# A change to a kernel

A Trainium2 kernel in raw Bass for eight cores. Each change is traced through the code before it is run; then its result is given, and at the end why.

## The inputs

From the reference program:

~~~python
kernel_name = 'mk_sandwich_d1_jaxref_1024_ed3015'
def setup_inputs(seed: int = 0):
    np.random.seed(seed)
    _w = jnp.asarray
    def _L0_attn_setup():
        import jax, jax.numpy as jnp
        import numpy as np
        B, L, C = (2, 4096, 1024)
        H, WIN = (16, 128)
        D = C // H
        key = jax.random.key(seed)
        ks = jax.random.split(key, 9)
        s = 0.02
        return {'x': jax.random.normal(ks[0], (B, L, C), jnp.float32), 'wq': jax.random.normal(ks[1], (C, C), jnp.float32) * s, 'bq': jnp.zeros((C,), jnp.float32), 'wk': jax.random.normal(ks[2], (C, C), jnp.float32) * s, 'bk': jnp.zeros((C,), jnp.float32), 'wv': jax.random.normal(ks[3], (C, C), jnp.float32) * s, 'bv': jnp.zeros((C,), jnp.float32), 'wo': jax.random.normal(ks[4], (C, C), jnp.float32) * s, 'bo': jnp.zeros((C,), jnp.float32)}
    _L0_attn_in = _L0_attn_setup()
    def _L0_ffn_setup():
        import jax, jax.numpy as jnp
        import numpy as np
        B, S, D_MODEL, D_HIDDEN = (4, 2048, 1024, 4096)
        def act_quant(x):
            scale = 127.0 / jnp.clip(jnp.max(jnp.abs(x), axis=-1, keepdims=True), 1e-05)
            return jnp.clip(jnp.round(x * scale), -128, 127) / scale
        def weight_quant(w):
            scale = 1.0 / jnp.clip(jnp.mean(jnp.abs(w)), 1e-05)
            return jnp.clip(jnp.round(w * scale), -1, 1) / scale
        def bit_linear(x, w):
            xq = x + jax.lax.stop_gradient(act_quant(x) - x)
            wq = w + jax.lax.stop_gradient(weight_quant(w) - w)
            return jnp.einsum('bsd,hd->bsh', xq, wq)
        def depthwise_conv1d(x_bcl, w, b):
            y = jax.lax.conv_general_dilated(x_bcl, w, window_strides=(1,), padding=[(1, 1)], dimension_numbers=('NCH', 'OIH', 'NCH'), feature_group_count=x_bcl.shape[1])
            return y + b[None, :, None]
        key = jax.random.key(seed)
        ks = jax.random.split(key, 5)
        lim1 = 1.0 / np.sqrt(D_MODEL)
        lim2 = 1.0 / np.sqrt(D_HIDDEN)
        limc = 1.0 / np.sqrt(3.0)
        return {'x': jax.random.normal(ks[0], (B, S, D_MODEL), dtype=jnp.float32), 'w1': jax.random.uniform(ks[1], (D_HIDDEN, D_MODEL), jnp.float32, -lim1, lim1), 'conv_w': jax.random.uniform(ks[2], (D_HIDDEN, 1, 3), jnp.float32, -limc, limc), 'conv_b': jax.random.uniform(ks[3], (D_HIDDEN,), jnp.float32, -limc, limc), 'w2': jax.random.uniform(ks[4], (D_MODEL, D_HIDDEN), jnp.float32, -lim2, lim2)}
    _L0_ffn_in = _L0_ffn_setup()
    _d = {
        "L0_attn_x": _L0_attn_in["x"],
        "L0_attn_wq": _L0_attn_in["wq"],
        "L0_attn_bq": _L0_attn_in["bq"],
        "L0_attn_wk": _L0_attn_in["wk"],
        "L0_attn_bk": _L0_attn_in["bk"],
        "L0_attn_wv": _L0_attn_in["wv"],
        "L0_attn_bv": _L0_attn_in["bv"],
        "L0_attn_wo": _L0_attn_in["wo"],
        "L0_attn_bo": _L0_attn_in["bo"],
        "L0_ffn_w1": _L0_ffn_in["w1"],
        "L0_ffn_conv_w": _L0_ffn_in["conv_w"],
        "L0_ffn_conv_b": _L0_ffn_in["conv_b"],
        "L0_ffn_w2": _L0_ffn_in["w2"],
    }
    _x0 = _d["L0_attn_x"]
    _d["L0_attn_x"] = jax.random.normal(jax.random.fold_in(jax.random.key(seed), 1), (8, 2048, 1024), dtype=_x0.dtype)
    del _x0
    return _d
~~~

## The kernel

This version passes the check below. Parts that the changes do not touch are left out, as marked.

~~~python
import contextlib
import numpy as np
import concourse.bass as bass
import concourse.mybir as mybir
from concourse.bass_utils import run_bass_kernel_spmd
F32 = mybir.dt.float32
BF16 = mybir.dt.bfloat16
I16 = mybir.dt.int16
F8 = mybir.dt.float8e4
AF = mybir.ActivationFunctionType
ALU = mybir.AluOpType
AXX = mybir.AxisListType.X
T = 2048
D = 1024
NT = T // 128
NC = D // 128
H = 16
NJ = 16
DH = 4096
HCH = 32
TS = 256
NS = T // TS
EPS = 1e-5
def build_nc():
    nc = bass.Bass("TRN2", target_bir_lowering=False,
                   detect_race_conditions=False)
    def din(name, shape):
        return nc.dram_tensor(name, shape, F32, kind="ExternalInput").ap()
# ... lines 29 to 41 left out
    dout = nc.dram_tensor("out", [T, D], F32, kind="ExternalOutput").ap()
    dx2 = nc.dram_tensor("x2sp", [T, D], F32, kind="Internal").ap()
    dw1f = nc.dram_tensor("w1f8", [128, NC * DH], F8, kind="Internal").ap()
    dx3t = nc.dram_tensor("x3tsp", [NT, 128, D], BF16, kind="Internal").ap()
    whole = contextlib.ExitStack()
    def sem(name):
        return whole.enter_context(nc.semaphore(name))
    def sems(name, n):
        return [sem(f"{name}{i}") for i in range(n)]
    def sb(st, name, shape, dt, side=None):
        return st.enter_context(nc.sbuf_tensor(name, shape, dt, side=side))
    def ps(st, name, shape, dt):
        return st.enter_context(nc.psum_tensor(name, shape, dt))
# ... lines 55 to 61 left out
    cws = sb(whole, "cws", [128, 3 * HCH], F32)
    mask01 = sb(whole, "sb_mask01", [128, 384], BF16)
    iden = sb(whole, "sb_iden", [128, 128], BF16)
    idenf = sb(whole, "sb_idenf", [128, 128], F32)
    halves = sb(whole, "sb_halves", [128, 2], F32)
    negC = sb(whole, "negC", [128, H], F32)
    mwc = sb(whole, "mwc", [128, 2], F32)
# ... lines 69 to 71 left out
    ones2 = sb(whole, "ones2", [128, 128], F32)
    mh1 = sb(whole, "mh1", [128, 1], F32)
    NP = H // 2
    LEAD = 24
    NU = NP * NJ
    NG = NP * 8
    VLAG = 5
    SA = 12
# ... lines 80 to 89 left out
    VA = [sb(st1, f"VA{j}", [128, H * 65], BF16) for j in range(NJ)]
    VP = sb(st1, "VP", [128, H * 65], BF16)
    QT = [sb(st1, f"QT{i}", [128, T], BF16) for i in range(2)]
    KT = [sb(st1, f"KT{i}", [128, T], BF16) for i in range(2)]
# ... lines 94 to 131 left out
    NW = 96
# ... lines 133 to 141 left out
    def piece_used(e, k):
        if k < SA:
            e.wait_ge(s_wsA, k + 1)
        else:
            e.wait_ge(s_wdv, k - SA + 1)
# ... lines 147 to 164 left out
        kind, i = slots[r - 2]
# ... lines 166 to 171 left out
    def win(j):
        q0, q1 = (j - 1) * 128, (j + 2) * 128
        c0 = max(0, -q0)
        q0r, q1r = max(q0, 0), min(q1, T)
        return q0r, q1r, c0, c0 + (q1r - q0r)
    mbias3 = mbias.ap().rearrange("p (b q) -> p b q", q=128)
    with nc.Block() as blk:
        @blk.sync
        def _(e):
            def x_load(t):
                if t >= 3:
                    e.wait_ge(s_l1a, t - 2)
                e.dma_start(out=xin[t % 3][:], in_=dx[t * 128:(t + 1) * 128, :]
                            ).then_inc(s_xin[t % 3], 16)
            def w_load(k):
                if k >= 4:
                    piece_used(e, k - 4)
                e.dma_start(out=wst[k % 4][:, :], in_=piece(k)).then_inc(s_wld[k % 4], 16)
            x_load(0)
            e.dma_start(out=idenf[:], in_=diden[:, :]).then_inc(s_idf, 16)
            x_load(1)
            x_load(2)
            e.dma_start(out=bvB[:, :], in_=dbv[0:1, :].partition_broadcast(128)).then_inc(s_bv, 16)
            for dst, src in ((bqs, dbq), (bks, dbk), (cbs, dcb), (cws, dcw), (halves, dhalves)):
                e.dma_start(out=dst[:], in_=src[:, :]).then_inc(s_small, 16)
            for t in range(3, NT):
                if t == 4:
                    e.wait_ge(s_wv, 32)
                x_load(t)
            for k in range(SA):
                w_load(k)
            for k in range(SA, 32 + 4):
                w_load(k)
            def sign_store(k):
                e.wait_ge(s_t3, k + 1)
                e.dma_start(out=dw1f[:, (k // 4) * DH + (k % 4) * 1024:(k // 4) * DH + (k % 4 + 1) * 1024],
                            in_=tern8[k % 4][:, :]).then_inc(s_tst[k % 4], 16)
            for k in range(36, NW):
                w_load(k)
                if k >= 40 and k % 2 == 0:
                    sign_store((k - 40) // 2)
            for k in range(28, 32):
                sign_store(k)
            for i in range(4):
                e.wait_ge(s_tst[i], 16 * 8)
# ... lines 217 to 384 left out
        def _(e):
            def wqk_load(p):
                for name, dst in (("wq", wqs), ("wk", wks)):
                    if p >= 2:
                        e.wait_ge(s_qk, 8 * (p - 2) + 8)
                    e.dma_start(out=dst[p % 2].ap().rearrange("p (i c) -> p i c", i=NC),
                                in_=dw[name].rearrange("(i p) c -> p i c", p=128)[:, :, p * 128:(p + 1) * 128]
                                ).then_inc(s_wqk[p % 2], 16)
            def rstd(t):
                e.wait_ge(s_l1v, t + 1)
                e.tensor_tensor(rs1[t % 2][:, :], ve1[t % 2][:, :], mh1[:, :], ALU.pow).then_inc(s_l1r, 1)
            for i in range(2):
                e.dma_start(out=wvs.ap().rearrange("p (i c) -> p i c", i=NC)[:, 4 * i:4 * i + 4, :],
                            in_=dw["wv"].rearrange("(i p) c -> p i c", p=128)[:, 4 * i:4 * i + 4, :]
                            ).then_inc(s_wv, 16)
            e.wait_ge(s_ones, 1)
            rstd(0)
            rstd(1)
            e.dma_start(out=mask01[:], in_=dmask[:, :]).then_inc(s_mask, 16)
            for t in range(2, NT):
                rstd(t)
                if t == 2:
                    wqk_load(0)
                if t == 4:
                    wqk_load(1)
                if t >= 6:
                    for j in (2 * t - 12, 2 * t - 11):
                        if j < NJ:
                            e.memset(VA[j].ap().rearrange("p (h c) -> p h c", c=65)[:, :, 64:65], 1.0)
            e.memset(VP[:, :], 0.0).then_inc(s_vones, 1)
            e.wait_ge(s_vmm, 32)
            for i in range(2):
                e.dma_start(out=wvs.ap().rearrange("p (i c) -> p i c", i=NC)[:, 4 * i:4 * i + 4, :],
                            in_=dw["wo"].rearrange("(i p) c -> p i c", p=128)[:, 4 * i:4 * i + 4, :]
                            ).then_inc(s_wo, 16)
            for p in range(2, NP):
                wqk_load(p)
            e.wait_ge(s_wo, 32)
# ... lines 423 to 425 left out
            def ownwait(ins):
                nonlocal nv
                ins.then_inc(s_v, 1)
                nv += 1
                e.wait_ge(s_v, nv)
# ... lines 431 to 607 left out
    with nc.Block() as blk:
        @blk.gpsimd
        def _(e):
            e.wait_ge(s_o1, 1)
            for t in range(NT + 1):
                if t < NT:
                    e.wait_ge(s_oaggr, t + 1)
                    e.tensor_tensor(rsA[t % 2][:, :], veA[t % 2][:, :], mh4[:, :], ALU.pow
                                    ).then_inc(s_orr, 1)
                if t >= 1:
                    e.wait_ge(s_x2agg, t)
                    e.tensor_tensor(rsB[(t - 1) % 3][:, :], veB[(t - 1) % 3][:, :], mh4[:, :], ALU.pow
                                    ).then_inc(s_x2rr, 1)
                if t < NT:
                    e.wait_ge(s_y, t + 1)
                    e.wait_ge(s_xre[t % 3], 16 * (t // 3 + 1))
                    if t >= 3:
                        e.wait_ge(s_xc, t - 2)
                        e.wait_ge(s_x2st[t % 3], 16 * (t // 3))
                    e.tensor_tensor(x2f[t % 3][:, :], yat[t % 2][:, :], xre[t % 3][:, :], ALU.add
                                    ).then_inc(s_x2, 1)
                    e.tensor_tensor(dgv[:, 6 * t:6 * t + 6, :], iden6, cw3[:, 6 * t:6 * t + 6, :],
                                    ALU.mult).then_inc(s_dg, 1)
        @blk.sync
        def _(e):
            def x3_store(t):
                e.wait_ge(s_x3ev, t + 1)
                e.dma_start(out=dx3t[t, :, :], in_=x3st[t % 2][:, :]).then_inc(s_x3st[t % 2], 16)
            def x2_store(t):
                e.wait_ge(s_x2, t + 1)
                e.dma_start(out=dx2[t * 128:(t + 1) * 128, :], in_=x2f[t % 3][:, :]
                            ).then_inc(s_x2st[t % 3], 16)
            def x3_load(s):
                for i in range(2):
                    t = 2 * s + i
                    e.wait_ge(s_x3st[t % 2], 16 * (t // 2 + 1))
                    e.dma_start(out=x3w[s].ap().rearrange("p (c n) -> p c n", n=260)[
                                    :, :, 2 + i * 128:2 + (i + 1) * 128],
                                in_=dx3t[t, :, :].rearrange("p (c n) -> p c n", n=128)
                                ).then_inc(s_x3l[s], 16)
            e.dma_start(out=bo2[:, :], in_=dbo[0:1, :].partition_broadcast(2)).then_inc(s_bo, 16)
            for t in range(NT + 3):
                if t < NT:
                    if t >= 3:
                        e.wait_ge(s_x2, t - 2)
                    e.dma_start(out=xre[t % 3][:], in_=dx[t * 128:(t + 1) * 128, :]
                                ).then_inc(s_xre[t % 3], 16)
                if t < 8:
                    e.dma_start(out=w1r[:, t * DH:(t + 1) * DH], in_=dw1f[:, t * DH:(t + 1) * DH]
                                ).then_inc(s_w1, 16)
                if 2 <= t < NT + 2:
                    x2_store(t - 2)
                if t >= 3:
                    x3_store(t - 3)
                if t in (10, 12):
                    x3_load((t - 10) // 2)
            for i in range(2):
                e.wait_ge(s_x3st[i], 16 * (NT // 2))
            for i in range(3):
                e.wait_ge(s_x2st[i], 16 * ((NT - i + 2) // 3))
        @blk.tensor
        def _(e):
            def o_transpose(t):
                if t >= 2:
                    e.wait_ge(s_oev, t - 1)
                for c in range(NC):
                    ins = e.transpose(ptrO[t % 2][:, c * 128:(c + 1) * 128],
                                      B2[t][:, c * 128:(c + 1) * 128], iden[:])
                ins.then_inc(s_otr, 1)
            def x3_transpose(t):
                e.wait_ge(s_x3q, t + 1)
                if t >= 2:
                    e.wait_ge(s_x3ev, t - 1)
                for c in range(NC):
                    ins = e.transpose(ptrX[t % 2][:, c * 128:(c + 1) * 128],
                                      x3q[t % 2][:, c * 128:(c + 1) * 128], iden[:])
                ins.then_inc(s_x3tr, 1)
            o_transpose(0)
            for t in range(NT + 3):
                if t + 1 < NT:
                    o_transpose(t + 1)
                if t < NT:
                    e.wait_ge(s_oev, t + 1)
                    for ofs in range(2):
                        if t >= 2:
                            e.wait_ge(s_y, t - 1)
                        po = po4[2 * (t % 2) + ofs]
                        for c in range(NC):
                            e.matmul(po[:, :], aT[t % 2][:, c * 128:(c + 1) * 128],
                                     wvs[:, c * D + ofs * 512:c * D + (ofs + 1) * 512],
                                     start=(c == 0), stop=False)
                        if t == 0:
                            e.wait_ge(s_brow, 1)
                        ins = e.matmul(po[:, :], ones1[:, :], borow[:, ofs * 512:(ofs + 1) * 512],
                                       start=False, stop=True)
                    ins.then_inc(s_pomm, 1)
                if t >= 3:
                    x3_transpose(t - 3)
        @blk.scalar
        def _(e):
            def o_evac(t):
                e.wait_ge(s_otr, t + 1)
                if t >= 2:
                    e.wait_ge(s_pomm, t - 1)
                e.copy(aT[t % 2][:, :], ptrO[t % 2][:, :]).then_inc(s_oev, 1)
            o_evac(0)
            for t in range(NT + 3):
                if t + 1 < NT:
                    o_evac(t + 1)
                if 1 <= t <= NT:
# ... lines 718 to 720 left out
                    e.activation(out=xcn[(t - 1) % 2][:, :], in_=x2f[(t - 1) % 3][:, :], func=AF.Identity,
                                 bias=agB[(t - 1) % 3][:, 0:1], scale=-1.0).then_inc(s_xc, 1)
                if t < NT:
                    e.wait_ge(s_onb, t + 1)
# ... lines 725 to 731 left out
                if 2 <= t < NT + 2:
# ... lines 733 to 735 left out
                    e.activation(out=x3q[t % 2][:, :], in_=q16[t % 2][:, :], func=AF.Identity, bias=0.0,
                                 scale=dqs[t % 2][:, :]).then_inc(s_x3q, 1)
                if t >= 3:
                    e.wait_ge(s_x3tr, t - 2)
# ... lines 740 to 746 left out
        def _(e):
            nonlocal nv
            def ownwait(ins):
                nonlocal nv
                ins.then_inc(s_v, 1)
                nv += 1
                e.wait_ge(s_v, nv)
            def o_stats(t):
# ... lines 755 to 758 left out
                e.tensor_scalar(out=veA[t % 2][:, :], in0=agA[t % 2][:, 1:2], scalar1=EPS, scalar2=None,
                                op0=ALU.add).then_inc(s_oaggr, 1)
            def x2_stats(t):
                e.wait_ge(s_x2, t + 1)
# ... lines 763 to 765 left out
                e.tensor_scalar(out=veB[t % 3][:, :], in0=agB[t % 3][:, 1:2], scalar1=EPS, scalar2=None,
                                op0=ALU.add).then_inc(s_x2agg, 1)
            def o_bias(t):
                e.wait_ge(s_orr, t + 1)
                e.tensor_scalar(out=nbA[t % 2][:, :], in0=agA[t % 2][:, 0:1], scalar1=-1.0,
                                scalar2=rsA[t % 2][:, :], op0=ALU.mult, op1=ALU.mult).then_inc(s_onb, 1)
            def x3_quant(t):
                e.wait_ge(s_xc, t + 1)
                ownwait(e.reduce_max(amx1[:, :], xcn[t % 2][:, :], axis=AXX, apply_absolute_value=True))
                e.wait_ge(s_x2rr, t + 1)
                ownwait(e.tensor_scalar(out=amx1[:, :], in0=amx1[:, :], scalar1=rsB[t % 3][:, :],
# ... lines 777 to 786 left out
                e.tensor_tensor(q16[t % 2][:, :], xcn[t % 2][:, :], qsc[:, 0:1].to_broadcast([128, D]),
                                ALU.mult).then_inc(s_q16, 1)
            e.memset(mh4[:, :], -0.5)
            e.memset(ones1[:, :], 1.0).then_inc(s_o1, 1)
            e.wait_ge(s_bo, 16)
            ownwait(e.tensor_copy(bohi[:, :], bo2[:, :]))
            ownwait(e.tensor_tensor(bolo[:, :], bo2[:, :], bohi[:, :], ALU.subtract))
            ownwait(e.tensor_scalar(out=bo2[:, :], in0=bohi[:, :], scalar1=idenf[0:2, 0:1], scalar2=None,
                                    op0=ALU.mult))
            e.scalar_tensor_tensor(out=borow[:, :], in0=bolo[:, :], scalar=idenf[0:2, 1:2], in1=bo2[:, :],
                                   op0=ALU.mult, op1=ALU.add).then_inc(s_brow, 1)
            for t in range(NT + 2):
                if t < NT:
# ... lines 800 to 806 left out
    st4.close()
    bwo.close()
    st5 = contextlib.ExitStack()
    Ab = [sb(st5, f"Ab_{i}", [128, 258], BF16) for i in range(4)]
    Hs = sb(st5, "Hs", [128, HCH * TS], F32)
    Hi = [sb(st5, f"Hi_{i}", [128, 4 * TS], I16) for i in range(3)]
    H2q = [sb(st5, f"H2q_{i}", [128, HCH * TS], BF16) for i in range(2)]
    apar = sb(st5, "apar", [128, 5 * TS], F32)
    amx = sb(st5, "amx", [128, TS], F32)
    vmx = sb(st5, "vmx", [128, 2], F32)
    vrc = sb(st5, "vrc", [128, 2], F32)
    dgr = sb(st5, "dgr", [128, TS], F32)
    sxB = sb(st5, "sxB", [128, TS], F32)
    sg = [sb(st5, f"sg_{i}", [128, 2], F32) for i in range(2)]
    sg2 = [sb(st5, f"sg2_{i}", [128, 2], F32) for i in range(2)]
    st24 = sb(st5, "st24", [128, 24], F32)
    ag4 = sb(st5, "ag4", [128, 4], F32)
    vae = sb(st5, "vae", [128, 2], F32)
    mhalf = sb(st5, "mhalf", [128, 2], F32)
    rsq = sb(st5, "rsq", [128, 2], F32)
    rrn = sb(st5, "rrn", [128, 2], F32)
    nbn = sb(st5, "nbn", [128, 2], F32)
    x4b = [sb(st5, f"x4b_{i}", [128, D], F32) for i in range(2)]
    x2re = [sb(st5, f"x2re_{i}", [128, D], F32) for i in range(2)]
    pA = [ps(st5, f"pA_{i}", [128, 512], F32) for i in range(2)]
    pC = [ps(st5, f"pC_{i}", [128, 512], F32) for i in range(2)]
    pM = [ps(st5, f"pM_{i}", [128, 512], F32) for i in range(4)]
    s_x2l = sems("s_x2l", 2)
    s_out = sems("s_out", 2)
# ... lines 836 to 840 left out
     s_pmst, s_vae, s_rsq, s_x2n, s_x4) = (sem(n) for n in (
         "s_amm", "s_aev", "s_cmm", "s_silu", "s_amx", "s_vtr", "s_dgr", "s_bc", "s_sxB",
         "s_hi", "s_h2q", "s_mm2", "s_pmst", "s_vae", "s_rsq", "s_x2n", "s_x4"))
    Hpnc = Hs.ap().rearrange("p (c n) -> p n c", c=HCH)
    NCK = NS * HCH
    sxB4 = sxB.ap().rearrange("p (a q) -> p a q", a=1).to_broadcast([128, 4, TS])
    def dg(k, c):
        return diag[:, (c * 3 + k) * 128:(c * 3 + k + 1) * 128]
    with nc.Block() as blk:
        @blk.sync
        def _(e):
            def x3_load(s):
# ... lines 853 to 887 left out
            for i in range(2):
                e.wait_ge(s_out[i], 16 * NS)
        @blk.tensor
        def _(e):
            def a_chunk(n):
                s, h = n // HCH, n % HCH
                if h == 0:
                    e.wait_ge(s_x3l[s % 2], 32 * (s // 2 + 1))
                    e.wait_ge(s_xhl, s + 1)
                if n >= 2:
                    e.wait_ge(s_aev, n - 1)
                for d in range(NC):
                    ins = e.matmul(pA[n % 2][:, 0:258],
                                   w1r[:, d * DH + h * 128:d * DH + (h + 1) * 128],
                                   x3w[s % 2][:, d * 260 + 1:d * 260 + 259],
                                   start=(d == 0), stop=(d == NC - 1))
                ins.then_inc(s_amm, 1)
            def conv_chunk(n):
                h = n % HCH
                e.wait_ge(s_aev, n + 1)
                if n >= 2:
                    e.wait_ge(s_silu, n - 1)
                if n >= HCH and h == 0:
                    e.wait_ge(s_dgr, n // HCH)
                if n >= HCH and h == 1:
                    e.wait_ge(s_sxB, n // HCH)
                for k in range(3):
                    ins = e.matmul(pC[n % 2][:, 0:TS], dg(k, h),
                                   Ab[n % 4][:, k:k + TS], start=(k == 0), stop=(k == 2))
                ins.then_inc(s_cmm, 1)
            def scale_transposes(s):
                e.wait_ge(s_amx, s + 1)
                e.transpose(pC[0][:, 0:128], amx[:, 0:128], idenf[:])
                e.transpose(pC[0][:, 128:256], amx[:, 128:256], idenf[:]).then_inc(s_vtr, 1)
            def scale_broadcast(s):
                e.wait_ge(s_dgr, s + 1)
                e.matmul(pC[1][:, 0:TS], ones2[:, :], dgr[:, :], start=True, stop=True
                         ).then_inc(s_bc, 1)
            def mm2_chunk(sm, i, h):
                if h % 4 == 0:
                    e.wait_ge(s_h2q, sm * 8 + h // 4 + 1)
                if sm == 0 and i == 0:
                    e.wait_ge(s_w2t, h + 1)
                for ofs in range(2):
                    if h == 0 and sm >= 1:
                        e.wait_ge(s_x4, 4 * (sm - 1) + i * 2 + ofs + 1)
                    ins = e.matmul(
                        pM[i * 2 + ofs][:, :],
                        H2q[sm % 2][:, h * TS + i * 128:h * TS + (i + 1) * 128],
                        w2r[:, h * D + ofs * 512:h * D + (ofs + 1) * 512],
                        start=(h == 0), stop=(h == HCH - 1))
                if h == HCH - 1:
                    ins.then_inc(s_mm2, 1)
# ... lines 941 to 944 left out
            for s in range(NS):
                for h in range(HCH):
                    n = s * HCH + h
                    if n + 2 < NCK:
                        a_chunk(n + 2)
                    conv_chunk(n)
                if s == 0:
                    scale_transposes(0)
                    scale_broadcast(0)
                else:
                    for i in range(2):
                        for h in range(HCH):
                            mm2_chunk(s - 1, i, h)
                            if i == 0 and h == 15:
                                scale_transposes(s)
                            if i == 0 and h == 27:
                                scale_broadcast(s)
            for i in range(2):
                for h in range(HCH):
                    mm2_chunk(NS - 1, i, h)
        @blk.scalar
        def _(e):
            def a_evac(n):
                e.wait_ge(s_amm, n + 1)
                if n >= 4:
                    e.wait_ge(s_cmm, n - 3)
                e.copy(Ab[n % 4][:, :], pA[n % 2][:, 0:258]).then_inc(s_aev, 1)
            a_evac(0)
            a_evac(1)
            for n in range(NCK):
                s, h = n // HCH, n % HCH
                if n + 2 < NCK:
                    a_evac(n + 2)
                e.wait_ge(s_cmm, n + 1)
                if s >= 1:
                    e.wait_ge(s_hi, (s - 1) * 8 + h // 4 + 1)
                e.activation(out=Hs[:, h * TS:(h + 1) * TS],
                             in_=pC[n % 2][:, 0:TS], func=AF.Silu,
                             bias=cbs[:, h:h + 1], scale=mwc[:, 0:1]).then_inc(s_silu, 1)
        @blk.gpsimd
        def _(e):
            def halo_cols(s):
                xw = x3w[s % 2].ap().rearrange("p (c n) -> p n c", n=260)
                if s >= 2:
                    e.wait_ge(s_amm, (s - 1) * HCH)
                if s == 0:
                    e.memset(xw[:, 1, :], 0.0)
                else:
                    e.tensor_copy(xw[:, 1, :], xhr[:, 2 * s - 1, 1, :])
                if s == NS - 1:
                    e.memset(xw[:, 258, :], 0.0).then_inc(s_xhl, 1)
                else:
                    e.tensor_copy(xw[:, 258, :], xhr[:, 2 * s + 2, 0, :]).then_inc(s_xhl, 1)
            halo_cols(0)
            halo_cols(1)
            for sm in range(NS):
                if sm + 2 < NS:
                    halo_cols(sm + 2)
                for i in range(2):
                    e.wait_ge(s_vae, 2 * sm + i + 1)
                    e.tensor_tensor(rsq[:, i:i + 1], vae[:, i:i + 1], mhalf[:, i:i + 1], ALU.pow
                                    ).then_inc(s_rsq, 1)
        @blk.vector
        def _(e):
            nonlocal nv
            def ownwait(ins):
                nonlocal nv
                ins.then_inc(s_v, 1)
                nv += 1
                e.wait_ge(s_v, nv)
            def row_stats(sm, i):
                e.wait_ge(s_mm2, 2 * sm + i + 1)
                for ofs in range(2):
                    k = i * 2 + ofs
                    ins = e.bn_stats(st24[:, k * 6:(k + 1) * 6], pM[k][:, :])
                ownwait(ins)
                ownwait(e.bn_aggr(ag4[:, 2 * i:2 * i + 2], st24[:, 12 * i:12 * i + 12]))
                e.tensor_scalar(out=vae[:, i:i + 1], in0=ag4[:, 2 * i + 1:2 * i + 2],
                                scalar1=sg2[sm % 2][:, i:i + 1], scalar2=EPS, op0=ALU.mult,
                                op1=ALU.add).then_inc(s_vae, 1)
            def row_out(sm, i):
                e.wait_ge(s_rsq, 2 * sm + i + 1)
                ownwait(e.tensor_tensor(rrn[:, i:i + 1], rsq[:, i:i + 1], sg[sm % 2][:, i:i + 1], ALU.mult))
                ownwait(e.tensor_scalar(out=nbn[:, i:i + 1], in0=ag4[:, 2 * i:2 * i + 1], scalar1=-1.0,
                                        scalar2=rrn[:, i:i + 1], op0=ALU.mult, op1=ALU.mult))
                e.wait_ge(s_x2l[i], 16 * (sm + 1))
                e.tensor_scalar(out=x2re[i][:, :], in0=x2re[i][:, :], scalar1=nbn[:, i:i + 1],
                                scalar2=None, op0=ALU.add).then_inc(s_x2n, 1)
                e.wait_ge(s_x2n, 2 * sm + i + 1)
                if sm >= 1:
                    e.wait_ge(s_out[i], 16 * sm)
                for ofs in range(2):
                    e.scalar_tensor_tensor(
                        out=x4b[i][:, ofs * 512:(ofs + 1) * 512], in0=pM[i * 2 + ofs][:, :],
                        scalar=rrn[:, i:i + 1], in1=x2re[i][:, ofs * 512:(ofs + 1) * 512],
                        op0=ALU.mult, op1=ALU.add).then_inc(s_x4, 1)
            def out_rows(sm):
                row_stats(sm, 0)
                if sm < NS - 2:
                    row_stats(sm, 1)
                    row_out(sm, 0)
                else:
                    row_out(sm, 0)
                    row_stats(sm, 1)
                row_out(sm, 1)
            def quant_round(g):
                e.wait_ge(s_hi, g + 1)
                if g >= 16:
                    e.wait_ge(s_mm2, 2 * (g // 8 - 1))
                e.tensor_copy(H2q[(g // 8) % 2][:, (g % 8) * 4 * TS:(g % 8 + 1) * 4 * TS],
                              Hi[g % 3][:, :]).then_inc(s_h2q, 1)
            def w2_signs():
                for k0 in range(0, HCH, 2):
                    for k in (k0, k0 + 1):
                        e.wait_ge(s_w2ld[k % 4], 16 * (k // 4 + 1))
                        if k >= 2:
                            e.wait_ge(s_w2t, k - 1)
                        e.tensor_scalar(out=t16f[k % 2][:, :], in0=wst4[k % 4][:, :],
                                        scalar1=swc[:, 1:2], scalar2=None, op0=ALU.mult
                                        ).then_inc(s_w2r, 1)
                        yield
                    for k in (k0, k0 + 1):
                        e.wait_ge(s_w2r, k + 1)
                        e.tensor_scalar(out=w2r[:, k * D:(k + 1) * D], in0=t16f[k % 2][:, :],
                                        scalar1=1.0, scalar2=-1.0, op0=ALU.min, op1=ALU.max,
                                        saturate=False).then_inc(s_w2t, 1)
                        yield
            e.memset(mhalf[:, :], -0.5)
            signs = w2_signs()
            for s in range(NS):
                for g, (c0, c1) in enumerate(((0, 8), (8, 16), (16, 24), (24, 30), (30, 32))):
                    if g == 4:
                        ownwait(e.tensor_tensor(apar[:, 0:512], apar[:, 0:512], apar[:, 512:1024],
                                                ALU.max))
                        ownwait(e.tensor_tensor(apar[:, 0:256], apar[:, 0:256], apar[:, 256:512],
                                                ALU.max))
                    if s < 2 and g < 4:
                        for _ in range(8):
                            next(signs, None)
                    e.wait_ge(s_silu, s * HCH + c1)
                    ownwait(e.reduce_max(apar[:, g * TS:(g + 1) * TS], Hpnc[:, :, c0:c1], axis=AXX,
                                         apply_absolute_value=True))
                if s >= 1:
                    e.wait_ge(s_vtr, s)
                e.tensor_tensor(amx[:, :], apar[:, 0:256], apar[:, 1024:1280], ALU.max
                                ).then_inc(s_amx, 1)
                e.wait_ge(s_vtr, s + 1)
                ownwait(e.reduce_max(vmx[:, :], pC[0].ap().rearrange("p (a q) -> p a q", q=128)[:, 0:2, :],
                                     axis=AXX))
                ownwait(e.tensor_scalar(out=vmx[:, :], in0=vmx[:, :], scalar1=1e-5, scalar2=None,
                                        op0=ALU.max))
                ownwait(e.reciprocal(vrc[:, :], vmx[:, :]))
                if s >= 1:
                    e.wait_ge(s_bc, s)
                e.tensor_scalar(out=dgr[:, 0:128], in0=idenf[:, :], scalar1=vrc[:, 0:1],
                                scalar2=127.0, op0=ALU.mult, op1=ALU.mult)
                e.tensor_scalar(out=dgr[:, 128:256], in0=idenf[:, :], scalar1=vrc[:, 1:2],
                                scalar2=127.0, op0=ALU.mult, op1=ALU.mult).then_inc(s_dgr, 1)
                ownwait(e.tensor_scalar(out=sg[s % 2][:, :], in0=vmx[:, :], scalar1=mwc[:, 1:2],
                                        scalar2=1.0 / 127.0, op0=ALU.mult, op1=ALU.mult))
                e.tensor_tensor(sg2[s % 2][:, :], sg[s % 2][:, :], sg[s % 2][:, :], ALU.mult)
                e.wait_ge(s_bc, s + 1)
                e.tensor_copy(sxB[:, :], pC[1][:, 0:TS]).then_inc(s_sxB, 1)
                e.wait_ge(s_sxB, s + 1)
                for g in range(8 * s, 8 * s + 8):
                    if g >= 3:
                        e.wait_ge(s_h2q, g - 2)
                    e.tensor_tensor(Hi[g % 3].ap().rearrange("p (a q) -> p a q", q=TS)[:, :, :],
                                    Hs[:, (g % 8) * 4 * TS:(g % 8 + 1) * 4 * TS].rearrange(
                                        "p (a q) -> p a q", q=TS), sxB4, ALU.mult
                                    ).then_inc(s_hi, 1)
                    if g % 8 >= 1:
                        quant_round(g - 1)
                quant_round(8 * s + 7)
                if s == 1:
                    for _ in signs:
                        pass
                    e.wait_ge(s_w2t, HCH)
                if s >= 1:
                    out_rows(s - 1)
            out_rows(NS - 1)
    st5.close()
    ffnw.close()
    b2.close()
    whole.close()
    return nc
_NC_CACHE = {}
def _get_nc():
    key = "nc"
    if key not in _NC_CACHE:
        _NC_CACHE[key] = build_nc()
    return _NC_CACHE[key]
def kernel(L0_attn_x, L0_attn_wq, L0_attn_bq, L0_attn_wk, L0_attn_bk,
# ... lines 1138 to 1140 left out
    B = x.shape[0]
# ... lines 1142 to 1169 left out
~~~

## The check

Each version is built for the chip and then run in the instruction-level simulator with its race detector on. The run must end, and the outputs must be finite and agree with the reference within bounds. A version can fail by a data race, a semaphore race, a deadlock, NaN or inf, wrong values, a read of memory that it has not written, or a refusal by the build. The simulator fills memory that was never written with NaN and refuses most reads of bytes that still belong to an earlier tile. The race detector takes semaphore waits and drains, with what follows from them, as order. Queue order serves between TensorE's matmuls and transposes, except in the row-tile case below; on another engine it does not order a compute instruction's write after an earlier compute instruction's read, whatever the distance. It also counts as data races, when nothing orders them, two engines on one PSUM bank and 32-partition quadrant, reads included; two matmuls from different row tiles of one tiling mode into one bank and quadrant; and two Pool instructions in which different Q7 cores both read or both write the same 16 partitions, the cores being counted from each operand's start partition. A wait on an engine's compute instruction covers its earlier compute instructions. Most reads of SBUF or PSUM bytes last written under another tensor's name are refused, padding included.

## Change 1, to the kernel above

~~~diff
--- before.py
+++ after.py
@@ -1,4 +1,5 @@
 import contextlib
+import itertools
 import numpy as np
 import concourse.bass as bass
 import concourse.mybir as mybir
@@ -21,6 +22,7 @@
 TS = 256
 NS = T // TS
 EPS = 1e-5
+RMAGIC = 12582912.0
 def build_nc():
     nc = bass.Bass("TRN2", target_bir_lowering=False,
                    detect_race_conditions=False)
@@ -807,18 +809,18 @@
     st4.close()
     bwo.close()
     st5 = contextlib.ExitStack()
-    Ab = [sb(st5, f"Ab_{i}", [128, 258], BF16) for i in range(4)]
+    RA = 12
+    Ab = [sb(st5, f"Ab_{i}", [128, 258], BF16) for i in range(RA)]
     Hs = sb(st5, "Hs", [128, HCH * TS], F32)
-    Hi = [sb(st5, f"Hi_{i}", [128, 4 * TS], I16) for i in range(3)]
     H2q = [sb(st5, f"H2q_{i}", [128, HCH * TS], BF16) for i in range(2)]
-    apar = sb(st5, "apar", [128, 5 * TS], F32)
+    apar = sb(st5, "apar", [128, 4 * TS], F32)
     amx = sb(st5, "amx", [128, TS], F32)
     vmx = sb(st5, "vmx", [128, 2], F32)
     vrc = sb(st5, "vrc", [128, 2], F32)
     dgr = sb(st5, "dgr", [128, TS], F32)
     sxB = sb(st5, "sxB", [128, TS], F32)
-    sg = [sb(st5, f"sg_{i}", [128, 2], F32) for i in range(2)]
-    sg2 = [sb(st5, f"sg2_{i}", [128, 2], F32) for i in range(2)]
+    sg = [sb(st5, f"sg_{i}", [128, 2], F32) for i in range(3)]
+    sg2 = [sb(st5, f"sg2_{i}", [128, 2], F32) for i in range(3)]
     st24 = sb(st5, "st24", [128, 24], F32)
     ag4 = sb(st5, "ag4", [128, 4], F32)
     vae = sb(st5, "vae", [128, 2], F32)
@@ -828,8 +830,8 @@
     nbn = sb(st5, "nbn", [128, 2], F32)
     x4b = [sb(st5, f"x4b_{i}", [128, D], F32) for i in range(2)]
     x2re = [sb(st5, f"x2re_{i}", [128, D], F32) for i in range(2)]
-    pA = [ps(st5, f"pA_{i}", [128, 512], F32) for i in range(2)]
-    pC = [ps(st5, f"pC_{i}", [128, 512], F32) for i in range(2)]
+    pA = [ps(st5, f"pA_{i}", [128, 512], F32) for i in range(3)]
+    pC = ps(st5, "pC", [128, 512], F32)
     pM = [ps(st5, f"pM_{i}", [128, 512], F32) for i in range(4)]
     s_x2l = sems("s_x2l", 2)
     s_out = sems("s_out", 2)
@@ -841,11 +843,39 @@
      s_pmst, s_vae, s_rsq, s_x2n, s_x4) = (sem(n) for n in (
          "s_amm", "s_aev", "s_cmm", "s_silu", "s_amx", "s_vtr", "s_dgr", "s_bc", "s_sxB",
          "s_hi", "s_h2q", "s_mm2", "s_pmst", "s_vae", "s_rsq", "s_x2n", "s_x4"))
+    s_cvd = sem("s_cvd")
     Hpnc = Hs.ap().rearrange("p (c n) -> p n c", c=HCH)
     NCK = NS * HCH
     sxB4 = sxB.ap().rearrange("p (a q) -> p a q", a=1).to_broadcast([128, 4, TS])
     def dg(k, c):
         return diag[:, (c * 3 + k) * 128:(c * 3 + k + 1) * 128]
+    def on_pe(n):
+        return n < 2 * HCH or n % 4 == 0
+    pe_count = list(itertools.accumulate(int(on_pe(n)) for n in range(NCK)))
+    def act_order(s):
+        order, todo = [], []
+        for h in range(HCH):
+            order.append(("A", h))
+            if h >= 2 and on_pe(s * HCH + h - 2):
+                order.append(("S", h - 2))
+            if not on_pe(s * HCH + h):
+                todo.append(h)
+            if h >= 8 and h % 2 == 1 and todo:
+                order.append(("S", todo.pop(0)))
+        for h in (HCH - 2, HCH - 1):
+            if on_pe(s * HCH + h):
+                order.append(("S", h))
+        return order + [("S", h) for h in todo]
+    silu_at = [[h for k, h in act_order(s) if k == "S"] for s in range(NS)]
+    def conv_done(e, n):
+        if on_pe(n):
+            e.wait_ge(s_cmm, pe_count[n])
+        else:
+            e.wait_ge(s_cvd, n + 1 - pe_count[n])
+    def silu_done(e, s, hs):
+        e.wait_ge(s_silu, s * HCH + max(silu_at[s].index(h) for h in hs) + 1)
+    def tap(k, h):
+        return cws[:, 3 * h + k:3 * h + k + 1]
     with nc.Block() as blk:
         @blk.sync
         def _(e):
@@ -894,34 +924,33 @@
                 if h == 0:
                     e.wait_ge(s_x3l[s % 2], 32 * (s // 2 + 1))
                     e.wait_ge(s_xhl, s + 1)
-                if n >= 2:
-                    e.wait_ge(s_aev, n - 1)
+                if n >= 3:
+                    e.wait_ge(s_aev, n - 2)
                 for d in range(NC):
-                    ins = e.matmul(pA[n % 2][:, 0:258],
+                    ins = e.matmul(pA[n % 3][:, 0:258],
                                    w1r[:, d * DH + h * 128:d * DH + (h + 1) * 128],
                                    x3w[s % 2][:, d * 260 + 1:d * 260 + 259],
                                    start=(d == 0), stop=(d == NC - 1))
                 ins.then_inc(s_amm, 1)
             def conv_chunk(n):
-                h = n % HCH
+                sl, h = n // HCH, n % HCH
                 e.wait_ge(s_aev, n + 1)
-                if n >= 2:
-                    e.wait_ge(s_silu, n - 1)
-                if n >= HCH and h == 0:
-                    e.wait_ge(s_dgr, n // HCH)
-                if n >= HCH and h == 1:
-                    e.wait_ge(s_sxB, n // HCH)
+                before = [c for c in range(h) if on_pe(sl * HCH + c)]
+                if before:
+                    silu_done(e, sl, before[-1:])
+                elif sl >= 1:
+                    e.wait_ge(s_sxB, sl)
                 for k in range(3):
-                    ins = e.matmul(pC[n % 2][:, 0:TS], dg(k, h),
-                                   Ab[n % 4][:, k:k + TS], start=(k == 0), stop=(k == 2))
+                    ins = e.matmul(pC[:, 0:TS], dg(k, h),
+                                   Ab[n % RA][:, k:k + TS], start=(k == 0), stop=(k == 2))
                 ins.then_inc(s_cmm, 1)
             def scale_transposes(s):
                 e.wait_ge(s_amx, s + 1)
-                e.transpose(pC[0][:, 0:128], amx[:, 0:128], idenf[:])
-                e.transpose(pC[0][:, 128:256], amx[:, 128:256], idenf[:]).then_inc(s_vtr, 1)
+                e.transpose(pC[:, 0:128], amx[:, 0:128], idenf[:])
+                e.transpose(pC[:, 128:256], amx[:, 128:256], idenf[:]).then_inc(s_vtr, 1)
             def scale_broadcast(s):
                 e.wait_ge(s_dgr, s + 1)
-                e.matmul(pC[1][:, 0:TS], ones2[:, :], dgr[:, :], start=True, stop=True
+                e.matmul(pC[:, 256:512], ones2[:, :], dgr[:, :], start=True, stop=True
                          ).then_inc(s_bc, 1)
             def mm2_chunk(sm, i, h):
                 if h % 4 == 0:
@@ -947,17 +976,18 @@
                     n = s * HCH + h
                     if n + 2 < NCK:
                         a_chunk(n + 2)
-                    conv_chunk(n)
-                if s == 0:
-                    scale_transposes(0)
-                    scale_broadcast(0)
-                else:
+                    if n == HCH:
+                        scale_transposes(0)
+                        scale_broadcast(0)
+                    if on_pe(n):
+                        conv_chunk(n)
+                if s >= 1:
                     for i in range(2):
                         for h in range(HCH):
                             mm2_chunk(s - 1, i, h)
-                            if i == 0 and h == 15:
+                            if i == 0 and h == 31:
                                 scale_transposes(s)
-                            if i == 0 and h == 27:
+                            if i == 1 and h == 8:
                                 scale_broadcast(s)
             for i in range(2):
                 for h in range(HCH):
@@ -965,22 +995,30 @@
         @blk.scalar
         def _(e):
             def a_evac(n):
+                sl, h = n // HCH, n % HCH
                 e.wait_ge(s_amm, n + 1)
-                if n >= 4:
-                    e.wait_ge(s_cmm, n - 3)
-                e.copy(Ab[n % 4][:, :], pA[n % 2][:, 0:258]).then_inc(s_aev, 1)
-            a_evac(0)
-            a_evac(1)
-            for n in range(NCK):
-                s, h = n // HCH, n % HCH
-                if n + 2 < NCK:
-                    a_evac(n + 2)
-                e.wait_ge(s_cmm, n + 1)
-                if s >= 1:
-                    e.wait_ge(s_hi, (s - 1) * 8 + h // 4 + 1)
-                e.activation(out=Hs[:, h * TS:(h + 1) * TS],
-                             in_=pC[n % 2][:, 0:TS], func=AF.Silu,
+                if n >= RA:
+                    conv_done(e, n - RA)
+                ins = e.copy(Ab[n % RA][:, :], pA[n % 3][:, 0:258])
+                if not on_pe(n):
+                    e.wait_ge(s_h2q, (sl - 1) * 8 + h // 4 + 1)
+                    ins = e.activation(out=Hs[:, h * TS:(h + 1) * TS], in_=pA[n % 3][:, 1:1 + TS],
+                                       func=AF.Identity, bias=0.0, scale=tap(1, h))
+                ins.then_inc(s_aev, 1)
+            def silu(n):
+                sl, h = n // HCH, n % HCH
+                hx = Hs[:, h * TS:(h + 1) * TS]
+                conv_done(e, n)
+                if on_pe(n) and sl >= 1:
+                    e.wait_ge(s_h2q, (sl - 1) * 8 + h // 4 + 1)
+                e.activation(out=hx, in_=pC[:, 0:TS] if on_pe(n) else hx, func=AF.Silu,
                              bias=cbs[:, h:h + 1], scale=mwc[:, 0:1]).then_inc(s_silu, 1)
+            for s in range(NS):
+                for kind, h in act_order(s):
+                    if kind == "A":
+                        a_evac(s * HCH + h)
+                    else:
+                        silu(s * HCH + h)
         @blk.gpsimd
         def _(e):
             def halo_cols(s):
@@ -997,13 +1035,27 @@
                     e.tensor_copy(xw[:, 258, :], xhr[:, 2 * s + 2, 0, :]).then_inc(s_xhl, 1)
             halo_cols(0)
             halo_cols(1)
-            for sm in range(NS):
-                if sm + 2 < NS:
-                    halo_cols(sm + 2)
-                for i in range(2):
-                    e.wait_ge(s_vae, 2 * sm + i + 1)
-                    e.tensor_tensor(rsq[:, i:i + 1], vae[:, i:i + 1], mhalf[:, i:i + 1], ALU.pow
-                                    ).then_inc(s_rsq, 1)
+            def row_power(sm, i):
+                e.wait_ge(s_vae, 2 * sm + i + 1)
+                e.tensor_tensor(rsq[:, i:i + 1], vae[:, i:i + 1], mhalf[:, i:i + 1], ALU.pow
+                                ).then_inc(s_rsq, 1)
+            def quant_scale(g):
+                e.wait_ge(s_sxB, g // 8 + 1)
+                hx = Hs[:, (g % 8) * 4 * TS:(g % 8 + 1) * 4 * TS].rearrange("p (a q) -> p a q", q=TS)
+                e.tensor_tensor(hx, hx, sxB4, ALU.mult).then_inc(s_hi, 1)
+            for s in range(NS):
+                if s >= 1:
+                    row_power(s - 1, 0)
+                for g in range(8 * s, 8 * s + 3):
+                    quant_scale(g)
+                if s >= 1:
+                    row_power(s - 1, 1)
+                for g in range(8 * s + 3, 8 * s + 8):
+                    quant_scale(g)
+                if s + 2 < NS:
+                    halo_cols(s + 2)
+            row_power(NS - 1, 0)
+            row_power(NS - 1, 1)
         @blk.vector
         def _(e):
             nonlocal nv
@@ -1020,11 +1072,11 @@
                 ownwait(ins)
                 ownwait(e.bn_aggr(ag4[:, 2 * i:2 * i + 2], st24[:, 12 * i:12 * i + 12]))
                 e.tensor_scalar(out=vae[:, i:i + 1], in0=ag4[:, 2 * i + 1:2 * i + 2],
-                                scalar1=sg2[sm % 2][:, i:i + 1], scalar2=EPS, op0=ALU.mult,
+                                scalar1=sg2[sm % 3][:, i:i + 1], scalar2=EPS, op0=ALU.mult,
                                 op1=ALU.add).then_inc(s_vae, 1)
             def row_out(sm, i):
                 e.wait_ge(s_rsq, 2 * sm + i + 1)
-                ownwait(e.tensor_tensor(rrn[:, i:i + 1], rsq[:, i:i + 1], sg[sm % 2][:, i:i + 1], ALU.mult))
+                ownwait(e.tensor_tensor(rrn[:, i:i + 1], rsq[:, i:i + 1], sg[sm % 3][:, i:i + 1], ALU.mult))
                 ownwait(e.tensor_scalar(out=nbn[:, i:i + 1], in0=ag4[:, 2 * i:2 * i + 1], scalar1=-1.0,
                                         scalar2=rrn[:, i:i + 1], op0=ALU.mult, op1=ALU.mult))
                 e.wait_ge(s_x2l[i], 16 * (sm + 1))
@@ -1038,21 +1090,21 @@
                         out=x4b[i][:, ofs * 512:(ofs + 1) * 512], in0=pM[i * 2 + ofs][:, :],
                         scalar=rrn[:, i:i + 1], in1=x2re[i][:, ofs * 512:(ofs + 1) * 512],
                         op0=ALU.mult, op1=ALU.add).then_inc(s_x4, 1)
-            def out_rows(sm):
-                row_stats(sm, 0)
-                if sm < NS - 2:
-                    row_stats(sm, 1)
-                    row_out(sm, 0)
-                else:
-                    row_out(sm, 0)
-                    row_stats(sm, 1)
-                row_out(sm, 1)
+            def conv(n):
+                h = n % HCH
+                hx = Hs[:, h * TS:(h + 1) * TS]
+                e.wait_ge(s_aev, n + 1)
+                ownwait(e.scalar_tensor_tensor(out=hx, in0=Ab[n % RA][:, 0:TS], scalar=tap(0, h),
+                                               in1=hx, op0=ALU.mult, op1=ALU.add))
+                e.scalar_tensor_tensor(out=hx, in0=Ab[n % RA][:, 2:2 + TS], scalar=tap(2, h),
+                                       in1=hx, op0=ALU.mult, op1=ALU.add).then_inc(s_cvd, 1)
             def quant_round(g):
                 e.wait_ge(s_hi, g + 1)
                 if g >= 16:
                     e.wait_ge(s_mm2, 2 * (g // 8 - 1))
-                e.tensor_copy(H2q[(g // 8) % 2][:, (g % 8) * 4 * TS:(g % 8 + 1) * 4 * TS],
-                              Hi[g % 3][:, :]).then_inc(s_h2q, 1)
+                e.tensor_scalar(out=H2q[(g // 8) % 2][:, (g % 8) * 4 * TS:(g % 8 + 1) * 4 * TS],
+                                in0=Hs[:, (g % 8) * 4 * TS:(g % 8 + 1) * 4 * TS], scalar1=RMAGIC,
+                                scalar2=-RMAGIC, op0=ALU.add, op1=ALU.add).then_inc(s_h2q, 1)
             def w2_signs():
                 for k0 in range(0, HCH, 2):
                     for k in (k0, k0 + 1):
@@ -1070,26 +1122,49 @@
                                         saturate=False).then_inc(s_w2t, 1)
                         yield
             e.memset(mhalf[:, :], -0.5)
+            def absmax(s, g):
+                silu_done(e, s, range(8 * g, 8 * g + 8))
+                ownwait(e.reduce_max(apar[:, g * TS:(g + 1) * TS], Hpnc[:, :, 8 * g:8 * g + 8], axis=AXX,
+                                     apply_absolute_value=True))
             signs = w2_signs()
             for s in range(NS):
-                for g, (c0, c1) in enumerate(((0, 8), (8, 16), (16, 24), (24, 30), (30, 32))):
-                    if g == 4:
-                        ownwait(e.tensor_tensor(apar[:, 0:512], apar[:, 0:512], apar[:, 512:1024],
-                                                ALU.max))
-                        ownwait(e.tensor_tensor(apar[:, 0:256], apar[:, 0:256], apar[:, 256:512],
-                                                ALU.max))
-                    if s < 2 and g < 4:
-                        for _ in range(8):
+                convs = [s * HCH + h for h in range(HCH) if not on_pe(s * HCH + h)]
+                if s >= 1:
+                    for g in range(8 * s - 8, 8 * s - 5):
+                        quant_round(g)
+                if s >= 2:
+                    row_stats(s - 2, 1)
+                for k, n in enumerate(convs):
+                    conv(n)
+                    if s >= 1 and k >= 1 and k % 2 == 1 and 3 + k // 2 < 8:
+                        quant_round(8 * s - 5 + k // 2)
+                    if k == 5:
+                        row_out(s - 2, 1)
+                    if n % HCH == 15:
+                        absmax(s, 0)
+                    if n % HCH == 23:
+                        absmax(s, 1)
+                if convs:
+                    absmax(s, 2)
+                else:
+                    for g in range(3):
+                        for _ in range(11):
                             next(signs, None)
-                    e.wait_ge(s_silu, s * HCH + c1)
-                    ownwait(e.reduce_max(apar[:, g * TS:(g + 1) * TS], Hpnc[:, :, c0:c1], axis=AXX,
-                                         apply_absolute_value=True))
+                        absmax(s, g)
+                if s >= 1 and not convs:
+                    for g in range(8 * s - 5, 8 * s):
+                        quant_round(g)
+                ownwait(e.tensor_tensor(apar[:, 0:256], apar[:, 0:256], apar[:, 256:512], ALU.max))
+                ownwait(e.tensor_tensor(apar[:, 0:256], apar[:, 0:256], apar[:, 512:768], ALU.max))
+                absmax(s, 3)
                 if s >= 1:
                     e.wait_ge(s_vtr, s)
-                e.tensor_tensor(amx[:, :], apar[:, 0:256], apar[:, 1024:1280], ALU.max
+                e.tensor_tensor(amx[:, :], apar[:, 0:256], apar[:, 768:1024], ALU.max
                                 ).then_inc(s_amx, 1)
+                if s >= 1:
+                    row_stats(s - 1, 0)
                 e.wait_ge(s_vtr, s + 1)
-                ownwait(e.reduce_max(vmx[:, :], pC[0].ap().rearrange("p (a q) -> p a q", q=128)[:, 0:2, :],
+                ownwait(e.reduce_max(vmx[:, :], pC.ap().rearrange("p (a q) -> p a q", q=128)[:, 0:2, :],
                                      axis=AXX))
                 ownwait(e.tensor_scalar(out=vmx[:, :], in0=vmx[:, :], scalar1=1e-5, scalar2=None,
                                         op0=ALU.max))
@@ -1100,29 +1175,26 @@
                                 scalar2=127.0, op0=ALU.mult, op1=ALU.mult)
                 e.tensor_scalar(out=dgr[:, 128:256], in0=idenf[:, :], scalar1=vrc[:, 1:2],
                                 scalar2=127.0, op0=ALU.mult, op1=ALU.mult).then_inc(s_dgr, 1)
-                ownwait(e.tensor_scalar(out=sg[s % 2][:, :], in0=vmx[:, :], scalar1=mwc[:, 1:2],
+                ownwait(e.tensor_scalar(out=sg[s % 3][:, :], in0=vmx[:, :], scalar1=mwc[:, 1:2],
                                         scalar2=1.0 / 127.0, op0=ALU.mult, op1=ALU.mult))
-                e.tensor_tensor(sg2[s % 2][:, :], sg[s % 2][:, :], sg[s % 2][:, :], ALU.mult)
+                e.tensor_tensor(sg2[s % 3][:, :], sg[s % 3][:, :], sg[s % 3][:, :], ALU.mult)
                 e.wait_ge(s_bc, s + 1)
-                e.tensor_copy(sxB[:, :], pC[1][:, 0:TS]).then_inc(s_sxB, 1)
-                e.wait_ge(s_sxB, s + 1)
-                for g in range(8 * s, 8 * s + 8):
-                    if g >= 3:
-                        e.wait_ge(s_h2q, g - 2)
-                    e.tensor_tensor(Hi[g % 3].ap().rearrange("p (a q) -> p a q", q=TS)[:, :, :],
-                                    Hs[:, (g % 8) * 4 * TS:(g % 8 + 1) * 4 * TS].rearrange(
-                                        "p (a q) -> p a q", q=TS), sxB4, ALU.mult
-                                    ).then_inc(s_hi, 1)
-                    if g % 8 >= 1:
-                        quant_round(g - 1)
-                quant_round(8 * s + 7)
+                if s >= 1:
+                    e.wait_ge(s_hi, 8 * s)
+                e.tensor_copy(sxB[:, :], pC[:, 256:512]).then_inc(s_sxB, 1)
                 if s == 1:
                     for _ in signs:
                         pass
                     e.wait_ge(s_w2t, HCH)
                 if s >= 1:
-                    out_rows(s - 1)
-            out_rows(NS - 1)
+                    row_out(s - 1, 0)
+            for g in range(8 * NS - 8, 8 * NS):
+                quant_round(g)
+            row_stats(NS - 2, 1)
+            row_out(NS - 2, 1)
+            for i in range(2):
+                row_stats(NS - 1, i)
+                row_out(NS - 1, i)
     st5.close()
     ffnw.close()
     b2.close()
~~~

### Trace

1. The hunks, in order.
 - `itertools` and `RMAGIC` are added.
 - `Ab` grows from 4 to 12 slots (`RA`). `Hi` goes, `apar` shrinks to 4 blocks, and `sg`/`sg2` become three deep.
 - `pA` becomes three banks and `pC` a single bank.
 - `s_cvd`, `on_pe`, `pe_count`, `act_order`, `silu_at`, `conv_done`, `silu_done` and `tap` are new.
 - TensorE: `a_chunk` uses `n % 3`; `conv_chunk` uses the one `pC` and new waits; `scale_broadcast` writes columns 256:512; the scale work of slice 0 moves to n = 32, later ones inside the mm2 loops.
 - ScalarE: `a_evac` may also write a centre tap into `Hs`; `silu` waits on `s_h2q` instead of `s_hi`.
 - Pool: `quant_scale` multiplies `Hs` in place and increments `s_hi`; `row_power` is split out.
 - VectorE: `conv` is new, `quant_round` reads `Hs` with the magic constant, and the main loop is reordered, with rounds of slice s-1 inside slice s.

2. Space. Per partition, `Ab` adds 8 × 516 = 4128 bytes and `sg`/`sg2` add 16. `Hi` releases 3 × 2048 = 6144 and `apar` 1024, so SBUF use falls. PSUM holds 3 + 1 + 4 = 8 banks, the Trainium skill's PSUM page giving 8 per partition. It fits.

3. `pA` and `Ab` reuse. `a_chunk(3)` waits `s_aev` ≥ 1, the evacuation of chunk 0, the previous holder of bank 0. `a_chunk(34)` waits ≥ 32, covering chunk 31 in bank 1. `a_evac(12)` calls `conv_done(e, 0)`, that is `s_cmm` ≥ `pe_count[0]` = 1, so slot 0 has been read. At n = 34, slot 10, chunk 22: `s_cmm` ≥ 23. These reuses are ordered.

4. Can `pC`, one bank now, be touched by two engines at once in slices 0 and 1? `conv_chunk(n)` waits for the silu of the previous PE chunk, so TensorE writes after ScalarE's read. `scale_transposes(0)` waits `s_amx` ≥ 1, and VectorE reaches that only after `absmax(0, 3)`, which waits `s_silu` ≥ 32. `scale_broadcast(0)` waits `s_dgr`, incremented after the `ownwait` on the read of columns 0:256. `conv_chunk(32)` has an empty `before`, sl = 1, and waits `s_sxB` ≥ 1, after VectorE's read of columns 256:512. The start flag clears bits for the bank, but nothing accumulates across these groups. Every pair has a wait.

5. Slice 0 by hand. `act_order(0)` gives A0, A1, A2, S0, A3, S1, …, A31, S29, S30, S31, so `silu_at[0]` is 0..31. No silu of slice 0 waits on `s_h2q`, since `sl >= 1` is false. VectorE runs three batches of 11 signs with `absmax(0, 0..2)`, waiting 8, 16, 24, then `absmax(0, 3)` at 32, then `amx`. TensorE at n = 32 issues `a_chunk(34)` (needs `s_aev` ≥ 32, met after A31), then the transposes and the broadcast. `sxB` is written and `s_sxB` becomes 1. Slice 0 ends.

6. Pool, first pass. `quant_scale(0)` to `quant_scale(7)` wait `s_sxB` ≥ 1 and raise `s_hi` to 8. The in-place write of `Hs` follows VectorE's waited reductions. `halo_cols(2)` then waits `s_amm` ≥ 32, which is met. Operands are SBUF and start at partition 0, so each Q7 core stays on its own 16 partitions.

7. VectorE at s = 1. `convs` is empty, because `on_pe(n)` is true for n < 64 and slice 1 holds n = 32..63. The first block `for g in range(8 * s - 8, 8 * s - 5)` is range(0, 3): rounds 0, 1, 2 wait `s_hi` ≥ 1, 2, 3 and leave `s_h2q` = 3. The conv loop has no trip. The `else` branch then runs `absmax(1, 0)`, `absmax(1, 1)`, `absmax(1, 2)`. Only after it does `if s >= 1 and not convs:` issue rounds 3 to 7.

8. What does ScalarE need for those reductions? In slice 1, `silu(n)` waits `s_h2q` ≥ `(sl - 1) * 8 + h // 4 + 1`. For h = 0..3 that is 1, for 4..7 it is 2, for 8..11 it is 3, and for h = 12 (n = 44) it is 4. `absmax(1, 0)` waits `s_silu` ≥ 32 + 8 = 40; silu 0..7 need `s_h2q` ≤ 2, so it passes. `absmax(1, 1)` covers h = 8..15 and waits `s_silu` ≥ 32 + 16 = 48. ScalarE completes h = 8..11, giving 44, and stops at h = 12 on `s_h2q` ≥ 4.

9. Could another instruction raise `s_h2q` to 4? Its only printed increment is in `quant_round`, on VectorE, where round 3 stands behind `absmax(1, 1)` and `absmax(1, 2)`. ScalarE cannot pass silu 12 to a later silu, because its queue is a strict FIFO by the Trainium skill's PSUM page, and the pending wait is on that engine's own stream. VectorE waits for 48 with `s_silu` at 44; ScalarE waits for 4 with `s_h2q` at 3. The cycle is closed. `next(signs, None)` can yield sign work but no round. The old code rounded all eight groups of a slice before the following slice's reductions, so this dependency had been satisfied.

10. Does the PE-side order offer an escape? `conv_chunk(45)` waits `silu_done` for chunk 12 of the slice, so TensorE stops too, after `a_chunk(47)`. Pool is past slice 0's scaling and waits on `s_vae` for `row_power(0, 0)`. Nothing progresses.

11. Is there a failure earlier than this point? `apar[:, 0:256]` is rewritten in slice 1 after its read by the `amx` instruction: VectorE waited `s_vtr` ≥ 1, which follows TensorE's wait on `s_amx`, so that is ordered. `Hs` group 0 is rewritten by silu 32 only after `s_h2q` ≥ 1, round 0's read. `H2q[0]` is written for the first time. `sg[1 % 3]` is not yet reached. The sign steps keep their own waits, `s_w2r` and `s_w2t`, with batches of 11 not altering their order. `x2_load` and `out_store`, with the rest of the sync queue, are partly left out and settle nothing here.

12. Remaining places, unreached: from slice 2, `conv` orders its two taps by `ownwait`; `row_stats(s - 2, 1)` uses `sg2[sm % 3]`, deep enough for slices s-2 to s. The later order of rounds, interleaved with convs, is not needed for the verdict.

13. Forecast. The mutual wait in slice 1 (`s_silu` ≥ 48 on VectorE against `s_h2q` ≥ 4 on ScalarE) does not depend on timing, since both engines meet it on every schedule. No race or bad read was found before it. The run should stop there without finishing.

Verdict before the run: it deadlocks (chance of passing: 2 in 100).

### Result

The version deadlocked.

~~~text
DeadlockException: Deadlock detected!
simulate(): machine quiescent with 5 timeline(s) still parked — deadlock:
  Core 0: DVE waits for ACT, ACT waits for DVE.
  Core 0: DVE is stuck at I-13166 (EventSemaphore, just before kernel.py:1127): s_silu (Sem192) is 44 and must be >= 48. ACT I-11398 (Activation, kernel.py:1014) would add 1, but comes 1 instruction after I-11397, where ACT is stuck; 211 more instructions would add to it.
  Core 0: ACT is stuck at I-11397 (EventSemaphore, just before kernel.py:1014): s_h2q (Sem199) is 3 and must be >= 4. DVE I-13195 (TensorScalarPtr, kernel.py:1105) would add 1, but comes 29 instructions after I-13166, where DVE is stuck; 60 more instructions would add to it.
  Core 0: SP is stuck at I-6953 (EventSemaphore, just before kernel.py:894): s_w2r (Sem186) is 28 and must be >= 32. DVE I-13173 (TensorScalarPtr, kernel.py:1114) would add 1, but comes 7 instructions after I-13166, where DVE is stuck; 3 more instructions would add to it.
  Core 0: PE is stuck at I-7700 (EventSemaphore, just before kernel.py:944): s_silu (Sem192) is 44 and must be >= 45. ACT I-11398 (Activation, kernel.py:1014) would add 1, but comes 1 instruction after I-11397, where ACT is stuck; 211 more instructions would add to it.
  Core 0: PL is stuck at I-12828 (EventSemaphore, just before kernel.py:1040): s_vae (Sem202) is 0 and must be >= 1. DVE I-13219 (TensorScalarPtr, kernel.py:1074) would add 1, but comes 53 instructions after I-13166, where DVE is stuck; 15 more instructions would add to it.
~~~

## Trying a fix

Step 9 found it: DVE's `s_silu` wait (44 of 48) is `absmax(1, 1)`, ACT's `s_h2q` wait (3 of 4) is `silu(44)`. A repair must issue rounds 3 to 7 before the reductions. The tail likewise puts `row_stats(NS - 2, 1)` behind rounds whose `s_hi` needs it.

~~~diff
--- before.py
+++ after.py
@@ -1145,4 +1145,7 @@
                     if n % HCH == 23:
                         absmax(s, 1)
+                if s >= 1 and not convs:
+                    for g in range(8 * s - 5, 8 * s):
+                        quant_round(g)
                 if convs:
                     absmax(s, 2)
@@ -1152,7 +1155,4 @@
                             next(signs, None)
                         absmax(s, g)
-                if s >= 1 and not convs:
-                    for g in range(8 * s - 5, 8 * s):
-                        quant_round(g)
                 ownwait(e.tensor_tensor(apar[:, 0:256], apar[:, 0:256], apar[:, 256:512], ALU.max))
                 ownwait(e.tensor_tensor(apar[:, 0:256], apar[:, 0:256], apar[:, 512:768], ALU.max))
@@ -1189,7 +1189,7 @@
                 if s >= 1:
                     row_out(s - 1, 0)
+            row_stats(NS - 2, 1)
             for g in range(8 * NS - 8, 8 * NS):
                 quant_round(g)
-            row_stats(NS - 2, 1)
             row_out(NS - 2, 1)
             for i in range(2):
~~~

Pool's first pass raises `s_hi` to 8 without any `s_vae` wait, so `s_h2q` reaches 8 before `absmax(1, 0)`. At the end, `row_stats(NS - 2, 1)` frees `row_power(NS - 2, 1)`, hence the last five `quant_scale` calls. Instruction and increment totals and space stay unchanged. Slices 2 to 7 appear ordered by hand, but were never run, and the partly omitted sync queue could hide another wait. Chance of passing: 85 in 100.

The patched version passed the check.

The pass shows that both cycles are gone in the simulator; the patched version was not run on a chip. The patch cures the fault, but "must issue rounds 3 to 7 before the reductions" asks too much: `absmax(1, 0)` needs none of them and `absmax(1, 1)` needs round 3. It orders more than the cycles require there, and it also holds rounds 56 to 58 behind `row_stats(NS - 2, 1)`, though they do not need it. No run tested that tail hunk alone.

## Why change 1 failed

The deciding rule comes from the code: each engine runs its stream in order, and a wait stays closed until the named count is reached. It decides the tail too, where the row statistics that Pool awaits stood after the rounds that need Pool. A chip would hang too: the waits are the program's own semaphores. The kernel before the change rounded all eight groups before the next slice's reductions.

The trace in hindsight. The forecast of a deadlock was right. Steps 7 to 9 decided it, and their counts are those of the message; the stops of TensorE and Pool in step 10 match as well. Step 12 left the later order of rounds unexamined and so missed the second cycle at the end of the kernel. That cycle follows from the code and no run displayed it; the patched version removes it. Step 11 set the sync queue aside because lines are left out; the message shows it stuck on `s_w2r`, which VectorE would raise.

To carry over. When a change defers one slice's releases into the next slice of an in-order engine, list for each of its waits the release that the awaited engine needs, and check that this release comes earlier in the stream; do this for a slice whose `convs` list is empty and for the code after the loop as well.
